# A change to a kernel

A Trainium2 kernel in raw Bass. Each change is traced through the code before it is run; then its result is given, and at the end why.

## The inputs

The reference program's inputs, by name, type and shape:

~~~text
L0_attn_a_hidden_states: float32 [2, 512, 512]
L0_attn_a_q_codes: int32 [512, 4096]
L0_attn_a_q_scales: float32 [4, 4096]
L0_attn_a_k_codes: int32 [512, 1024]
L0_attn_a_k_scales: float32 [4, 1024]
L0_attn_a_v_codes: int32 [512, 1024]
L0_attn_a_v_scales: float32 [4, 1024]
L0_attn_a_o_codes: int32 [4096, 512]
L0_attn_a_o_scales: float32 [32, 512]
L0_attn_b_Wq: float32 [512, 512]
L0_attn_b_Wk: float32 [512, 128]
L0_attn_b_Wv: float32 [512, 128]
L0_attn_b_Wo: float32 [512, 512]
L0_ffn_gate_w: float32 [8, 512]
L0_ffn_lora_A: float32 [8, 64, 512]
L0_ffn_lora_B: float32 [8, 512, 64]
~~~

## The kernel

This version passes the check below. Parts that the changes do not touch are left out, as marked.

~~~python
from contextlib import ExitStack
import numpy as np
import concourse.bass as bass
from concourse import mybir
F32 = mybir.dt.float32
F16 = mybir.dt.float16
BF16 = mybir.dt.bfloat16
I32 = mybir.dt.int32
U32 = mybir.dt.uint32
ALU = mybir.AluOpType
ACT = mybir.ActivationFunctionType
AX = mybir.AxisListType.X
P = 128
B, S, D = 2, 512, 512
TOK = B * S
NT = TOK // P
ST = S // P
KT = D // P
EPS = 1e-5
A_HEADS, KV_HEADS, A_HD = 32, 8, 128
GROUP = A_HEADS // KV_HEADS
B_HEADS, B_HD = 32, 16
B_ST = 4 * B_HD
B_VD = B_HD + 1
# ... lines 25 to 54 left out
RING = [("q", 2), ("cc", 6), ("oo", 3),
# ... lines 56 to 63 left out
TAIL_BANK = {3: 6, 4: 5, 5: 1, 6: 6, 7: 4}
T_OFF = {0: 0, 1: S, 3: S + 3 * P, 2: 2 * S}
LN_BANK = {0: (0, 1, 0, 1, 6, 1, 6, 6), 2: (2, 3, 2, 3, 2, 3, 2, 3)}
XN_BANK = {1: (3, 2), 3: (4, 3)}
HALF = NT // 2
GATE_BANK = [(7, 4), (5, 7)]
MT_BANK = [2, 0]
PEAK_BANK = 5
CTX_BANK = 5
# ... lines 73 to 79 stand in the diff
EARLY = 5
B_MASK_W, B_MASK = 0, 2 * P
B_CONSTS = 3 * P
MAX_AT = 3 * B_HD
MAX_DN, MAX_W = 2.0 ** -15, -2.0 ** 15
LOADS = 10
LOTS = (("lora_a", "gate", "lora_b"), ("b_q", "b_kv", "b_o"))
WEIGHTS = LOTS[0] + LOTS[1]
W_COLS = {"lora_a": KT * EXPERTS * RANK, "lora_b": KT * D, "b_q": KT * D, "b_kv": KT * 2 * KV_HEADS * B_HD,
          "b_o": KT * D, "gate": KT * EXPERTS}
QUANT = ("q", "k", "v", "o")
QUANT_COLS = {"q": P, "k": P // 4, "v": P // 4, "o": P}
def set_place(q):
    return q % KV_HEADS, q // KV_HEADS
def step_bank(at):
    return 4 - 2 * (at % 2) if at < EARLY else 2 * (at % 2)
# ... lines 96 to 101 left out
def ring_holder(kind, k, place):
    i = ring_place(kind, k) - 4
    while i >= -28:
        held, back = RING[i % 28], i < 0
        before = held[0] in ("cc", "oo")
        if place == "start":
            there = not back and held[0] == "n"
        elif place == "first":
            there = held[0] == "n" if back else not before
        elif place == "last":
            there = back or held[0] != "n"
        elif place == "tail":
            there = held[0] != "n" if back else before
        else:
            there = True
        if there:
            return held[0], held[1], int(back)
        i -= 4
    return None
def build(nc, t_in, out):
    ctx = ExitStack()
    with ctx:
        def sb(name, shape, dt):
            return ctx.enter_context(nc.sbuf_tensor(name, shape, dt))
        def sem(name):
            return ctx.enter_context(nc.semaphore(name))
        banks = ctx.enter_context(nc.psum_tensor("bank", [P, 8, 512], F32))
        bank = [banks[:, i] for i in range(8)]
# ... lines 130 to 134 left out
        ident = sb("ident", [P, P], F32)
# ... lines 136 to 186 left out
        def sa(name, shape, dt):
            return a_ctx.enter_context(nc.sbuf_tensor(name, shape, dt))
# ... lines 189 to 200 left out
        wq_lo = sa("wq_lo", [P, KT, 512], F16)
        wkv_hi = sa("wkv_hi", [P, 2, KT, P], F16)
        wkv_lo = sa("wkv_lo", [P, 2, KT, P], F16)
        wo_hi = sa("wo_hi", [P, 2, GROUP, D], F16)
        wo_lo = sa("wo_lo", [P, 2, GROUP, D], F16)
# ... lines 206 to 209 left out
        q_hi = arena[:, 0:2048].bitcast(F16).rearrange("p (s n) -> p s n", s=8)
        q_lo = arena[:, 2048:4096].bitcast(F16).rearrange("p (s n) -> p s n", s=8)
        ctx_hi = arena[:, 4096:6144].bitcast(F16).rearrange("p (s n) -> p s n", s=8)
        ctx_lo = arena[:, 6144:8192].bitcast(F16).rearrange("p (s n) -> p s n", s=8)
        k_hi = arena[:, 8192:8704].bitcast(F16).rearrange("p (s n) -> p s n", s=B)
        k_lo = arena[:, 8704:9216].bitcast(F16).rearrange("p (s n) -> p s n", s=B)
        v_hi = arena[:, 9216:9728].bitcast(F16).rearrange("p (s n) -> p s n", s=B)
        v_lo = arena[:, 9728:10240].bitcast(F16).rearrange("p (s n) -> p s n", s=B)
        raw = {"lora_a": qcode_f.rearrange("p g n -> p (g n)"), "lora_b": qscale[:].rearrange("p g n -> p (g n)"),
               "gate": kvscale[:].rearrange("p i g n -> p (i g n)")[:, 0:W_COLS["gate"]],
               "b_kv": kvcode_f.rearrange("p i g n -> p (i g n)"), "b_q": ocode_f.rearrange("p g n -> p (g n)"),
               "b_o": oscale[:].rearrange("p g n -> p (g n)")}
# ... lines 222 to 224 left out
        qt_b = sb("qt_b", [P, B_HEADS // 2, TOK], F16)
        kt_b = sb("kt_b", [P, KV_HEADS, TOK], F16)
        bv = sb("bv", [P, NT, KV_HEADS * B_VD + P // GROUP - B_VD + 1], F32)
        ctx_b = sb("ctx_b", [P, NT, D], F32)
        hs = sb("hs", [P, 2, D], F32)
        mt_hi = sb("mt_hi", [P, 2, D], F16)
        mt_lo = sb("mt_lo", [P, 2, D], F16)
# ... lines 232 to 243 left out
        hidden = hidden_.enter_context(nc.sbuf_tensor("hidden", [P, NT, EXPERTS * RANK], F32))
        hidden_.close()
        stage = ExitStack()
        def staged(name, shape, dt):
            return stage.enter_context(nc.sbuf_tensor(name, shape, dt))
# ... lines 249 to 259 stand in the diff
        def key_bank(load):
            return bank[KEY_BANKS[load % 3]]
        def a_bank(i, s):
            return (s % 2, 0) if i == 3 else A_BANK[i]
        def a_rows(i, s):
# ... lines 265 to 274 left out
        w_scaled, whi_done, wlo_done = (sem(n) for n in ("w_scaled", "whi_done", "wlo_done"))
# ... lines 276 to 296 left out
        bq_ps, bkv_ps, bq_mul, bk_mul, bq_rot, bk_rot, bq_hi, bk_hi, bv_done, bq_lo, bk_lo = (
            sem(n) for n in ("bq_ps", "bkv_ps", "bq_mul", "bk_mul", "bq_rot", "bk_rot", "bq_hi", "bk_hi",
                             "bv_done", "bq_lo", "bk_lo"))
        bkept, zeros_done, stacks_set = (sem(n) for n in ("bkept", "zeros_done", "stacks_set"))
        d_mturn = [sem(f"d_mturn{c}") for c in range(2)]
        d_mrows = [[sem(f"d_mrows{c}{i}") for i in range(2)] for c in range(2)]
        d_q, d_k = ([sem(f"{n}{i}") for i in range(2)] for n in ("d_q", "d_k"))
        d_sel, bs_ps, bs_read, bsplit, bsplit_done, bk_ps, bexp, brden, bctxt_ps, bctxt, bctx_ps, bctx = (
            sem(n) for n in ("d_sel", "bs_ps", "bs_read", "bsplit", "bsplit_done", "bk_ps", "bexp", "brden", "bctxt_ps",
                             "bctxt", "bctx_ps", "bctx"))
# ... lines 307 to 323 left out
        def rows_landed(c, t):
            return 16 * (HALF * (c // 2) + t // 2 + 1)
        block = ctx.enter_context(nc.Block())
        N_CONST = 3
        @block.sync
        def _(sp):
            x_in = t_in["x"].rearrange("b s d -> (b s) d").rearrange("(t p) d -> p t d", p=P)
            sp.dma_start(scn, t_in["scales"]).then_inc(d_scale, 16)
            sp.dma_start(ident[:], t_in["ident"]).then_inc(d_ident, 16)
            for t in range(ST):
                sp.dma_start(x[:, t], x_in[:, t]).then_inc(d_x[t], 16)
            load_codes(sp, "q", 0)
            load_scales(sp, "q", 0)
            for dst, src in ((cos_a, "cos_a"), (sin_a, "sin_a"), (mask_f, "mask")):
                sp.dma_start(dst[:], t_in[src]).then_inc(d_const, 16)
            sp.dma_start(x[:, ST:NT, :], x_in[:, ST:NT, :]).then_inc(d_x[ST], 16)
            load_codes(sp, "o", 0)
            load_scales(sp, "o", 0)
            for dst, src in ((cos_b, "cos_b"), (sin_b, "sin_b")):
                sp.dma_start(dst[:], t_in[src]).then_inc(d_table, 16)
            sp.dma_start(sel_f[:], t_in["sel"]).then_inc(d_sel, 16)
            def turn_head(j, s, first):
                sp.wait_ge(plo_done, 32 * j + 4 * s + 4)
                if not (first and s < 2):
                    sp.wait_ge(ctx_ps, 8 * j + s - 1)
                sp.dma_start_transpose(p_turned[:, s % 2], p_row[:, s % 2].rearrange("p c n -> p (c n)")
# ... lines 350 to 352 left out
                    turn_head(j, s, j == 0)
            def turn_rows(c, t):
                sp.wait_ge(xt_done, NT * c + t + 1)
                sp.dma_start_transpose(xt[:, :, :, t * P:(t + 1) * P].rearrange("p i k n -> p (i k) n"),
# ... lines 357 to 389 stand in the diff
            for t in range(NT):
                sp.wait_ge(y_added, NT + B * ST + t + 1)
                sp.dma_start(o_out[:, t, :], x[:, t, :]).then_inc(d_out, 16)
            sp.wait_ge(d_out, 16 * NT)
        @block.gpsimd
        def _(pool):
# ... lines 396 to 402 left out
            def ln_rsqrt(c, t):
                pool.wait_ge(ln_stat, 3 * (NT * c + t) + 3)
                pool.tensor_tensor(rstd[:, t:t + 1], mv[:, t, 1:2], minus_half[:], ALU.pow).then_inc(ln_rstd, 1)
# ... lines 406 to 416 left out
            def deq_q(j, h, n):
                pool.wait_ge(q_code, j)
                pool.wait_ge(d_wscale["q"], 16 * j + 16)
                c = slice(h * P, (h + 1) * P)
# ... lines 421 to 502 left out
            ln_rsqrt(0, 0)
            ln_rsqrt(0, 1)
            first_product("k")
            ln_rsqrt(0, 2)
            ln_rsqrt(0, 3)
# ... lines 508 to 513 left out
            ln_rsqrt(0, ST)
            first_low("q2")
            rope_add(0, ("k", 0))
            ln_rsqrt(0, ST + 1)
# ... lines 518 to 520 left out
            ln_rsqrt(0, ST + 2)
# ... lines 522 to 524 left out
            ln_rsqrt(0, ST + 3)
# ... lines 526 to 534 left out
            def w_low(n, part, parts):
                pool.wait_ge(whi_done, WEIGHTS.index(n) + 1)
                w = W_COLS[n] // parts
                c = slice(part * w, (part + 1) * w)
                pool.tensor_tensor(w_lo[n][:, c], raw[n][:, c], w_hi[n][:, c], ALU.subtract).then_inc(wlo_done, 1)
            largest()
            ln_rsqrt(1, 0)
            ln_rsqrt(1, 1)
            w_low("lora_a", 0, 4)
            ln_rsqrt(1, 2)
            w_low("lora_a", 1, 4)
            w_low("lora_a", 2, 4)
            w_low("lora_a", 3, 4)
            w_low("gate", 0, 1)
            ln_rsqrt(1, ST - 1)
# ... lines 550 to 557 stand in the diff
                        pool.wait_ge(wfull_done, 2 * ph + t // HALF + 1)
                    pool.wait_ge(h_done, NT * ph + t + 1)
                    if t >= 2:
                        pool.wait_ge(mt_ps, 2 * NT * ph + t - 1)
                    pool.tensor_tensor(hs[:, t % 2].rearrange("p (e r) -> p e r", e=EXPERTS),
# ... lines 563 to 565 left out
                    if ph == 0 and t in between:
                        w_low(*between[t])
            pool.wait_ge(wlo_done, 9)
            pool.memset(m_stack[:].rearrange("p k c i n -> p (k c i n)").bitcast(F32), 0.0).then_inc(zeros_done, 1)
            pool.memset(max_dn[:], MAX_DN).then_inc(zeros_done, 1)
            pool.wait_ge(d_sel, 16)
            pool.tensor_tensor(sel[:], sel_f[:], one[:].broadcast_to([P, B_CONSTS]), ALU.mult).then_inc(zeros_done, 1)
            pool.memset(bv[:, :, 0:KV_HEADS * B_VD].rearrange("p t (h d) -> p t h d", d=B_VD)[:, :, :, B_HD:B_VD], 1.0
# ... lines 574 to 581 stand in the diff
            twice = float(np.full(2, MAX_W, np.float16).view(np.float32)[0])
            pool.memset(q_stack[:].rearrange("p i n -> p (i n)").bitcast(F32).rearrange(
                "p (g w) -> p g w", w=B_ST // 2)[:, :, MAX_AT // 2:], 0.0).then_inc(stacks_set, 1)
            pool.memset(k_stack[:].rearrange("p i n -> p (i n)").bitcast(F32).rearrange(
                "p (g w) -> p g w", w=B_ST // 2)[:, :, MAX_AT // 2:], twice).then_inc(stacks_set, 1)
            def keys_low(t):
                pool.wait_ge(bk_hi, t + 1)
                st = k_stack[:, t % 2].rearrange("p (h e a d) -> p h e a d", h=KV_HEADS, e=4, a=2)
# ... lines 590 to 596 left out
            def keys_rot(t):
                i2 = t % 2
                pool.wait_ge(bk_mul, t + 1)
                pool.tensor_tensor(rk1[:, i2], rk1[:, i2], rk2[:, i2], ALU.add).then_inc(bk_rot, 1)
            def queries_low(t):
                i2 = t % 2
                pool.wait_ge(bq_hi, t + 1)
                st = q_stack[:, i2].rearrange("p (h a e d) -> p h a e d", h=B_HEADS, a=2, e=2)
                pool.tensor_tensor(st[:, :, 1, 0], rq1[:, i2].rearrange("p (h d) -> p h d", d=B_HD), st[:, :, 0, 0],
                                   ALU.subtract).then_inc(bq_lo, 1)
            def b_split(q, c):
# ... lines 608 to 610 left out
                term = m_stack[:, q % 2, c].rearrange("p i (f n) -> p i f n", f=2)[:, :, :, MAX_AT:MAX_AT + 2]
                pool.wait_ge(bs_read, STEP_AT[(q,) + LAST_OF[c]] + 1)
                if q >= 2:
                    pool.wait_ge(d_mturn[c], 16 * (q - 1))
# ... lines 615 to 620 left out
            def b_keep(q, kt, loads):
                pool.wait_ge(bexp, LOADS * q + loads)
                home = GROUP * ((q + 1) % 2)
                block = pt[:, home:home + GROUP, T_OFF[kt]:T_OFF[kt] + P]
                pool.affine_select(block, block, [[0, GROUP], [1, P]], ALU.is_ge, 0.0, base=0, channel_multiplier=-1).then_inc(bkept, 1)
            for t in range(NT):
# ... lines 627 to 635 stand in the diff
                    b_split(0, 0)
            keys_low(NT - 1)
            b_split(1, 0)
            b_split(1, 1)
            for q in range(SETS):
                if q + 2 < SETS:
# ... lines 642 to 644 left out
                if q + 2 < SETS:
# ... lines 646 to 648 left out
            for t in range(NT):
                ln_rsqrt(3, t)
            weighted(1)
        @block.scalar
        def _(act):
            def ln_hi(c, t):
                act.wait_ge(xt_ps, NT * (c // 2) + t + 1)
                act.activation(xt_hi[:, :, t * P:(t + 1) * P],
                               bank[LN_BANK[c][t]][:].rearrange("p (k n) -> p k n", k=KT),
                               ACT.Copy, scale=X_UP).then_inc(xthi_done, 1)
            def row_hi(c, t):
# ... lines 660 to 662 left out
                act.activation(rows[:, t % 2, 0], bank[XN_BANK[c][t % 2]][:], ACT.Copy, scale=X_UP).then_inc(xthi_done, 1)
# ... lines 664 to 671 left out
            def first_codes(name):
# ... lines 673 to 677 left out
                else:
                    h = slice(int(name[1]) * P, (int(name[1]) + 1) * P)
# ... lines 680 to 683 left out
            def first_high(name):
# ... lines 685 to 691 left out
                else:
                    h = slice(int(name[1]) * P, (int(name[1]) + 1) * P)
                    hi, w = wq_hi[:, :, h], qcode_f[:, :, h]
                act.activation(hi, w, ACT.Copy).then_inc(first_hi, 1)
# ... lines 696 to 720 left out
            def rope_hi(j, name):
# ... lines 722 to 724 left out
                act.activation((k_hi if kind == "k" else q_hi)[:, i], rt1[:, u % 2], ACT.Copy).then_inc(rothi_done, 1)
            def v_high(j, b):
                act.wait_ge(proj_ps, 12 * j + V_AT[b] + 1)
                act.activation(v_hi[:, b], bank[ring_bank("v", b)][:], ACT.Copy, scale=PROJ_DN
                               ).then_inc(vhi_done, 1)
            def a_exps(j, s):
                n = 8 * j + s
                act.wait_ge(smax_done, 4 * n + 4)
                act.activation(shift[:, s % 2], smax[:, s % 2], ACT.Copy, scale=c_score[:, 1:2]
                               ).then_inc(shift_done, 1)
                act.wait_ge(shift_done, n + 1)
                for i in PROB_ORDER:
                    c = A_ORDER.index(i)
                    act.activation(a_rows(i, s), a_rows(i, s), ACT.Exp, bias=shift[:, s % 2, c:c + 1], scale=c_score[:, 0:1],
# ... lines 739 to 749 stand in the diff
                        f, part, c = i % 2, i // 2 % 2, i // 4
                        act.activation(pt[:, home + 2 * c + f, part * S:(part + 1) * S], ps, ACT.Exp,
                                       scale=c_score_b[:, 0:1]).then_inc(bexp, 1)
                    else:
                        f = i - 8
                        act.activation(pt[:, home + f:home + f + 3:2, 2 * S:TRI], ps.rearrange("p (c n) -> p c n", c=2),
# ... lines 756 to 762 stand in the diff
                    act.wait_ge(d_turned[s % 2], 64 * j + 16 * (s // 2))
                for i in PROB_ORDER:
                    c = A_ORDER.index(i)
                    act.activation(p_row[:, s % 2, HI_AT[i]:HI_AT[i] + P_STEP * i + 1:P_STEP], turned_back(i, s),
                                   ACT.Copy, scale=rden[:, s % 2, c:c + 1]).then_inc(phi_done, 1)
            def ctx_high(j, kind, s):
                act.wait_ge(ctx_ps, 8 * j + s + 1)
                act.activation(ctx_hi[:, s], bank[ring_bank(kind, s)][:], ACT.Copy, scale=1.0 / P_UP
# ... lines 771 to 861 left out
            def w_scale(n):
                i = WEIGHTS.index(n)
                act.wait_ge(invw_done[i // 3], 1)
                act.activation(raw[n], raw[n], ACT.Copy, scale=inv_w[:, i:i + 1]).then_inc(w_scaled, 1)
            def w_high(n):
                act.wait_ge(w_scaled, WEIGHTS.index(n) + 1)
                act.activation(w_hi[n][:], raw[n], ACT.Copy).then_inc(whi_done, 1)
# ... lines 869 to 881 left out
            beside = [(w, n) for n in LOTS[1] for w in (w_scale, w_high)]
            def m_high(m, src_scale):
                act.wait_ge(mt_ps, m + 1)
                act.activation(mt_hi[:, m % 2], bank[MT_BANK[m % 2]][:],
                               ACT.Copy, scale=src_scale).then_inc(mthi_done, 1)
            def gate_exp(ph, h):
                ts = slice(h * HALF, (h + 1) * HALF)
                act.wait_ge(dif_done, 2 * ph + h + 1)
                act.activation(ex[:, ts], dif[:, ts], ACT.Exp, scale=c_gate[:, 0:1]).then_inc(ex_done, 1)
            def h_out(ph, t):
                act.wait_ge(h_ps, NT * ph + t + 1)
                act.activation(hidden[:, t], bank[t % 2][:], ACT.Copy).then_inc(h_done, 1)
            def experts(ph):
                c = 1 + 2 * ph
                m0 = ph * 2 * NT
                for t in range(3):
                    h_out(ph, t)
                    row_hi(c, 5 + t)
                for t in range(3, NT - 1):
# ... lines 901 to 916 stand in the diff
                i2 = t % 2
                act.wait_ge(bk_mul, t + 1)
                act.activation(heads_v(bv, t), bank[6 + t % 2][:, P:2 * P].rearrange("p (h d) -> p h d", d=B_HD),
                               ACT.Copy, scale=PROJ_DN_B).then_inc(bv_done, 1)
                act.wait_ge(bq_rot, t + 1)
                if t >= 2:
                    act.wait_ge(d_q[t % 2], 16 * (t // 2))
                st = q_stack[:, i2].rearrange("p (h a e d) -> p h a e d", h=B_HEADS, a=2, e=2)
                rq = rq1[:, i2].rearrange("p (h d) -> p h d", d=B_HD).unsqueeze(2)
                act.activation(st[:, :, 0], rq.broadcast_to([P, B_HEADS, 2, B_HD]), ACT.Copy).then_inc(bq_hi, 1)
                act.wait_ge(bk_rot, t + 1)
                if t >= 2:
                    act.wait_ge(d_k[t % 2], 16 * (t // 2))
                st = k_stack[:, i2].rearrange("p (h e a d) -> p h e a d", h=KV_HEADS, e=4, a=2)
                rk = rk1[:, i2].rearrange("p (h d) -> p h d", d=B_HD).unsqueeze(2)
                act.activation(st[:, :, :, 0], rk.broadcast_to([P, KV_HEADS, 4, B_HD]), ACT.Copy).then_inc(bk_hi, 1)
# ... lines 933 to 938 left out
            for q in range(SETS + 2):
                if q < SETS:
                    b_exps(q, range(LOADS - 2))
                if 1 <= q <= SETS:
                    b_ctx_out(q - 1)
                if q < SETS:
# ... lines 945 to 956 left out
        def _(pe):
# ... lines 958 to 961 left out
            def ln_t(c, t):
# ... lines 963 to 965 left out
                for k in range(KT):
                    mm = pe.transpose(bank[LN_BANK[c][t]][:, k * P:(k + 1) * P],
                                      xn[:, t % 2, k * P:(k + 1) * P], ident[:])
                mm.then_inc(xt_ps, 1)
            def keep_busy(k, n):
                for _ in range(n):
                    pe.matmul(bank[k][:, 0:S - P], mask_w[:, 0:P], mask_w[:, 0:S - P], start=True, stop=True)
            pe.wait_ge(d_ident, 16)
            pe.wait_ge(amaxq_done, 4)
            pe.transpose(bank[2][0:4, 0:P], amax_q[:], ident[:]).then_inc(redq, 1)
# ... lines 976 to 984 left out
            def ring_wait(j, kind, k, place):
# ... lines 986 to 988 left out
                name, i, back = held
                if name in ("c", "cc"):
                    pe.wait_ge(ctx_done, 8 * (j - back - (name == "cc")) + i + 1)
                elif name in ("o", "oo"):
                    pe.wait_ge(o_added, NT * (j - back - (name == "oo")) + i + 1)
                elif name == "n":
                    pe.wait_ge(proj_read, 12 * (j - back + 1) + PROJ_AT[i] + 1)
                else:
                    pe.wait_ge(proj_read, 12 * (j - back) + PROJ_AT[name, i] + 1)
            def project(j, kind, s, place):
# ... lines 999 to 1012 left out
                if kind == "v":
                    for t in range(ST):
                        c0 = (b * ST + t) * P
                        for g in range(KT):
                            mm = three(o_ap[:, t * P:(t + 1) * P], xt_hi[:, g, c0:c0 + P], xt_lo[:, g, c0:c0 + P],
                                       wkv_hi[:, 1, g], wkv_lo[:, 1, g], g, KT)
                else:
                    for g in range(KT):
# ... lines 1021 to 1023 left out
                        mm = three(o_ap[:], a_hi, a_lo, xt_hi[:, g, cols], xt_lo[:, g, cols], g, KT)
                mm.then_inc(proj_ps, 1)
            def scores(j, s, first, zeros_to=None):
# ... lines 1027 to 1033 left out
                for i in A_ORDER:
# ... lines 1035 to 1048 left out
                    mm = pe.matmul(o_ap, q_lo[:, s, qs], k_hi[:, b, 0:w], start=False, stop=True)
                    if i != 0:
                        mm.then_inc(s_ps, 1)
            def a_pv(j, kind, s, ring_j, place):
# ... lines 1053 to 1058 left out
                for kt in range(ST):
# ... lines 1060 to 1067 left out
                    mm = pe.matmul(o_ap, v_lo[:, b, vs], hi, start=False, stop=(kt == ST - 1))
                mm.then_inc(ctx_ps, 1)
            def a_out(j, half, kind, t, ring_j, place):
# ... lines 1071 to 1074 left out
                pe.wait_ge(ctx_done, 8 * j + GROUP * (b + 1))
                ts = slice((t % ST) * P, (t % ST + 1) * P)
                for hh in range(GROUP):
                    mm = three(bank[ring_bank(kind, t)][:], ctx_hi[:, b * GROUP + hh, ts],
                               ctx_lo[:, b * GROUP + hh, ts], wo_hi[:, half, hh], wo_lo[:, half, hh], hh, GROUP)
                mm.then_inc(o_ps, 1)
            def tail_out(t, heads):
# ... lines 1082 to 1086 left out
                pe.wait_ge(ctx_done, 8 * j + GROUP * b + heads[-1] + 1)
                ts = slice((t % ST) * P, (t % ST + 1) * P)
                for hh in heads:
                    mm = three(bank[TAIL_BANK[t]][:], ctx_hi[:, b * GROUP + hh, ts], ctx_lo[:, b * GROUP + hh, ts],
                               wo_hi[:, 1, hh], wo_lo[:, 1, hh], hh, GROUP)
                if heads[-1] == GROUP - 1:
                    mm.then_inc(o_ps, 1)
# ... lines 1094 to 1203 left out
            def turn(m, src, ready, count):
                pe.wait_ge(ready, count)
                if m >= 2:
                    pe.wait_ge(mt_done, m - 1)
                bk = bank[MT_BANK[m % 2]]
                for k in range(KT):
                    mm = pe.transpose(bk[:, k * P:(k + 1) * P], src[:, k * P:(k + 1) * P], ident[:])
                mm.then_inc(mt_ps, 1)
            def second(m, name):
                wh = w_hi[name][:].rearrange("p (k n) -> p k n", k=KT)
                wl = w_lo[name][:].rearrange("p (k n) -> p k n", k=KT)
                pe.wait_ge(mt_done, m + 1)
                if m >= 2:
                    pe.wait_ge(y_added, m - 1)
                for k in range(KT):
                    ks = slice(k * P, (k + 1) * P)
                    mm = three(bank[y_bank(m)][:], mt_hi[:, m % 2, ks], mt_lo[:, m % 2, ks], wh[:, k], wl[:, k], k, KT)
                mm.then_inc(y_ps, 1)
            def wide(out_ap, t, name, n, ks=range(KT)):
                wh = w_hi[name][:].rearrange("p (k n) -> p k n", k=KT)
                wl = w_lo[name][:].rearrange("p (k n) -> p k n", k=KT)
                ts = slice(t * P, (t + 1) * P)
                for k in ks:
                    mm = three(out_ap, xt_hi[:, k, ts], xt_lo[:, k, ts], wh[:, k], wl[:, k], k, KT)
                return mm
            def experts(ph):
                c = 1 + 2 * ph
                m0, f0 = ph * 2 * NT, ph * NT
                if ph == 0:
                    pe.wait_ge(wlo_done, 5)
                    pe.wait_ge(o_added, NT * (KV_HEADS - 1) + 3)
                for t in range(NT):
                    if t == NT - 1 and ph == 0:
                        pe.wait_ge(redw[1], 3)
                        pe.transpose(bank[PEAK_BANK][:, P:P + 3], w_peaks[0:3], ident[0:3, 0:3]).then_inc(redw[1], 1)
# ... lines 1239 to 1241 left out
                    if t == NT - 3 and ph == 0:
                        pe.wait_ge(amaxw_done[1], 3)
                        pe.transpose(bank[PEAK_BANK][0:3, 0:P], amax_w[:, 3:6], ident[:]).then_inc(redw[1], 1)
# ... lines 1245 to 1250 left out
                    wide(bank[GATE_BANK[ph][t // HALF]][:, e0:e0 + EXPERTS], t, "gate", EXPERTS).then_inc(g_ps, 1)
# ... lines 1252 to 1257 left out
                if ph == 0:
                    pe.wait_ge(wlo_done, 9)
# ... lines 1260 to 1270 left out
            def b_mask(out_at):
                for n in range(2):
                    w = B_MASK_W + n * P
                    m = B_MASK + n * P // 2
                    for f in range(2):
                        rows = slice(f * P // 2, (f + 1) * P // 2)
                        mm = pe.matmul(out_at[f][:, n * P // 2:(n + 1) * P // 2], sel[rows, w:w + P],
                                       sel[rows, m:m + P // 2], start=False, stop=(n == 1))
                return mm
            def b_scores(q, c, i):
                j, b = set_place(q)
                at = STEP_AT[q, c, i]
                if j == 0 and i == 3 and c == 0:
                    for i2 in range(2):
                        pe.wait_ge(d_q[i2], 16 * ST // 2 * (b + 1))
                        pe.wait_ge(d_k[i2], 16 * ST // 2 * (b + 1))
                if at >= 2:
                    pe.wait_ge(bs_read, at - 1)
                pieces = {1: ((0, 1, 0), (1, 1, 2 * P)), 2: ((c, 2, P), (c, 0, 0)), 3: ((c, 3, 0),)}[i]
                for pair, ti, o in pieces:
                    for f in range(2):
                        rows = slice(f * P // 2, (f + 1) * P // 2)
                        pe.matmul(bank[step_bank(at) + f][:, o:o + (ti + 1) * P],
                                  qt_b[rows, 2 * j + pair, b * S + ti * P:b * S + (ti + 1) * P],
                                  kt_b[rows, j, b * S:b * S + (ti + 1) * P], start=True, stop=False)
                    mm = b_mask([bank[step_bank(at) + f][:, o + ti * P:o + (ti + 1) * P] for f in range(2)])
                mm.then_inc(bs_ps, 1)
            def b_keys(q, step):
                j, b = set_place(q)
                load = LOADS * q + 2 * step
                heads = range(2)
                out_at = [key_bank(load + f) for f in heads]
                if load >= 2:
                    pe.wait_ge(bexp, load - 1)
                if step in (0, 2):
                    pe.wait_ge(d_mrows[step // 2][q % 2], 32 * (q // 2 + 1))
                if load == 0:
                    pe.wait_ge(bs_read, EARLY)
                if step == 4:
                    pieces = ((0, 2, 0), (1, 2, 2 * P))
                else:
                    c = step // 2
                    pieces = ((c, 1, 0), (c, 3, 3 * P)) if step % 2 else ((c, 0, 0),)
                for c, kt, o in pieces:
                    for f in heads:
                        rows = slice(f * P // 2, (f + 1) * P // 2)
                        mm = pe.matmul(out_at[f][:, o:o + S - kt * P], kt_b[rows, j, b * S + kt * P:b * S + (kt + 1) * P],
                                       qt_b[rows, 2 * j + c, b * S + kt * P:(b + 1) * S], start=True, stop=True)
                mm.then_inc(bk_ps, 2)
            pe.wait_ge(wlo_done, 9 + 4 + 2)
            def project_q(t, first=True, last=True):
# ... lines 1322 to 1325 left out
                mm = wide(bank[t % 2][:], t, "b_q", D, range(0 if first else KT // 2, KT if last else KT // 2))
                if last:
                    mm.then_inc(bq_ps, 1)
            def project_kv(t):
# ... lines 1330 to 1333 left out
                wide(bank[6 + t % 2][:, 0:2 * P], t, "b_kv", 2 * P).then_inc(bkv_ps, 1)
# ... lines 1335 to 1342 left out
            b_scores(0, 0, 3)
            project_q(NT - 1, last=False)
            b_scores(0, 0, 2)
            b_scores(0, BOTH, 1)
            project_q(NT - 1, first=False)
            b_scores(0, 1, 3)
            b_scores(0, 1, 2)
            project_kv(NT - 1)
            b_scores(1, 0, 3)
            pe.wait_ge(bq_mul, NT)
            b_scores(1, 0, 2)
            pe.wait_ge(bs_read, EARLY)
            keep_busy(CTX_BANK, 4)
            b_scores(1, BOTH, 1)
            keep_busy(CTX_BANK, 6)
            b_scores(1, 1, 3)
            pe.wait_ge(bv_done, NT)
            b_keys(0, 0)
            b_scores(1, 1, 2)
            keep_busy(CTX_BANK, 3)
            b_keys(0, 1)
# ... lines 1364 to 1371 stand in the diff
                    rows = slice(hh * P // GROUP, (hh + 1) * P // GROUP)
                    mm = pe.matmul(bank[CTX_BANK][rows, kt * P:S], bv[:, b * ST + kt, j * B_VD:j * B_VD + P // GROUP],
                                   pt[:, GROUP * ((quad + 1) % 2) + hh, T_OFF[kt]:T_OFF[kt] + w], start=(kt == 0),
                                   stop=(kt == ST - 1))
                if kt == ST - 1:
# ... lines 1377 to 1442 stand in the diff
        def _(dve):
            def power_of_two(value, inv, c, red, done, largest, steps):
                dve.wait_ge(red, steps)
                dve.tensor_scalar(value[:, c], largest, 1e-30, None, ALU.max).then_inc(red, 1)
# ... lines 1447 to 1461 left out
            def ln_norm(c, t):
# ... lines 1463 to 1465 left out
                elif t >= 2:
                    dve.wait_ge(xt_ps, NT * (c // 2) + t - 1)
                dve.wait_ge(ln_rstd, i + 1)
                to = bank[XN_BANK[c][t % 2]][:] if c % 2 else xn[:, t % 2]
                dve.tensor_scalar(to, x[:, t], mv[:, t, 0:1], rstd[:, t:t + 1], ALU.subtract,
# ... lines 1471 to 1500 left out
            dve.tensor_scalar(diag_q[:], ident[0:4, 0:4], top_q[:, 0:1], None, ALU.mult).then_inc(top_done, 1)
# ... lines 1502 to 1537 left out
            def rope(j, name):
# ... lines 1539 to 1544 left out
                ps = bank[ring_bank(*name, isinstance(j, int) and j == 0)]
                dve.tensor_tensor(rt2[0:h, u % 2], ps[h:P], sin_a[h:P], ALU.mult)
                dve.tensor_tensor(rt2[h:P, u % 2], ps[0:h], sin_a[0:h], ALU.mult)
                dve.tensor_tensor(rt1[:, u % 2], ps[:], cos_a[:], ALU.mult).then_inc(proj_read, 1)
# ... lines 1549 to 1595 left out
            def w_factors(lot):
# ... lines 1597 to 1607 left out
                dve.tensor_tensor(c_score_b[:, 0:1], p["b_q"], p["b_kv"], ALU.mult).then_inc(chain, 1)
                dve.tensor_tensor(c_out_b[:], p["b_kv"], p["b_o"], ALU.mult).then_inc(chain, 1)
# ... lines 1610 to 1743 left out
            def step(ins):
# ... lines 1745 to 1749 left out
            def gate_choice(ph, h):
                ts = slice(h * HALF, (h + 1) * HALF)
                tiles = range(h * HALF, (h + 1) * HALF)
                dve.wait_ge(g_ps, NT * ph + (h + 1) * HALF)
# ... lines 1754 to 1766 left out
            def gate_weights(ph, h):
                ts = slice(h * HALF, (h + 1) * HALF)
# ... lines 1769 to 1774 left out
                dve.tensor_tensor(wfull[:, ts], chosen[:, ts, 0], chosen[:, ts, 1], ALU.add).then_inc(wfull_done, 1)
# ... lines 1776 to 1814 left out
            def rope_products(src, o1, o2, t):
# ... lines 1816 to 1819 left out
                for a in range(2):
                    sn = sin_b[:, t % ST, a].unsqueeze(1)
                    dve.tensor_tensor(v2[:, :, a], s4[:, :, 1 - a], sn.broadcast_to([P, heads, H2]), ALU.mult)
                return dve.tensor_tensor(o1.rearrange("p (h d) -> p h d", d=H2),
                                         src.rearrange("p (h d) -> p h d", d=H2),
# ... lines 1825 to 1838 stand in the diff
                dve.wait_ge(bs_ps, at + 1)
                if q >= 2 and (c, i) in ((0, 3), (1, 3)):
                    dve.wait_ge(bsplit_done, 2 * (q - 2) + 2)
                if i == 2:
                    dve.tensor_reduce(smax_b[:, q % 2, c, :, 2], two[:, :, P:4 * P], AX, ALU.max)
                    last = dve.tensor_reduce(smax_b[:, q % 2, c, :, 0], two[:, :, 0:P], AX, ALU.max)
                elif i == 1:
                    last = dve.tensor_reduce(smax_b[:, q % 2, :, :, 1].rearrange("p c f -> p f c"),
                                             two.rearrange("p f (c n) -> p f c n", c=2), AX, ALU.max)
                else:
                    last = dve.tensor_reduce(smax_b[:, q % 2, c, :, i], two, AX, ALU.max)
                last.then_inc(bs_read, 1)
            def rope_q(t):
                dve.wait_ge(bq_ps, t + 1)
                if t >= 2:
                    dve.wait_ge(bq_lo, t - 1)
# ... lines 1855 to 1869 left out
            b_max(0, 0, 3)
            b_max(0, 0, 2)
            b_max(0, BOTH, 1)
            rope_q(NT - 1)
            b_max(0, 1, 3)
            b_max(0, 1, 2)
            rope_k(NT - 1)
            for c, i in SET_STEPS:
                b_max(1, c, i)
# ... lines 1879 to 1882 left out
            def out_add(t):
                y_add(NT + t, t, c_out_b)
                dve.wait_ge(y_added, NT + t + 1)
                ln_stats(3, t)
# ... lines 1887 to 1898 stand in the diff
                    out_add(0)
                if q == SETS - 1:
                    out_add(1)
                    m_both(NT + 2)
                if q == SETS:
                    dve.wait_ge(bexp, LOADS * SETS)
# ... lines 1905 to 1983 left out
        "b_q": tiles(a["L0_attn_b_Wq"]), "b_o": tiles(a["L0_attn_b_Wo"]),
        "b_kv": tiles(np.concatenate([a["L0_attn_b_Wk"], a["L0_attn_b_Wv"]], axis=1)),
# ... lines 1986 to 1996 left out
~~~

## The check

Each version is built for the chip and then run in the instruction-level simulator with its race detector on. The run must end, and the outputs must be finite and agree with the reference within bounds. A version can fail by a data race, a semaphore race, a deadlock, NaN or inf, wrong values, a read of memory that it has not written, or a refusal by the build. The simulator fills memory that was never written with NaN and refuses most reads of bytes that still belong to an earlier tile.

## Change 1, to the kernel above

~~~diff
--- before.py
+++ after.py
@@ -73,7 +73,12 @@
 SETS = 2 * KV_HEADS
 BOTH = 2
 SET_STEPS = ((0, 3), (0, 2), (BOTH, 1), (1, 3), (1, 2))
-B_STEPS = [(_q, _c, _i) for _q in range(SETS) for _c, _i in SET_STEPS]
+CTX_STEPS = SETS - 3
+B_STEPS = [(_q, _c, _i) for _q in range(2) for _c, _i in SET_STEPS]
+for _q in range(SETS - 1):
+    B_STEPS += [(_q + 2, _c, _i) for _c, _i in SET_STEPS[:4] if _q + 2 < SETS]
+    B_STEPS += [(_q - 2, "ctx", 0)] if _q >= 2 else []
+    B_STEPS += [(_q + 2, _c, _i) for _c, _i in SET_STEPS[4:] if _q + 2 < SETS]
 STEP_AT = {step: i for i, step in enumerate(B_STEPS)}
 LAST_OF = {0: (BOTH, 1), 1: (1, 2)}
 KEY_BANKS = (4, 6, 7)
@@ -249,11 +254,10 @@
         rq1 = staged("rq1", [P, 2, D], F32)
         rq2 = staged("rq2", [P, 2, D], F32)
         rk1, rk2 = (hs[:, 1, c0:c0 + 2 * P].rearrange("p (i n) -> p i n", i=2) for c0 in (0, 2 * P))
+        k_stack = staged("k_stack", [P, 2, KV_HEADS * 2 * B_ST], F16)
         q_stack = staged("q_stack", [P, 2, B_HEADS * B_ST], F16)
-        k_stack = staged("k_stack", [P, 2, KV_HEADS * 2 * B_ST], F16)
         stage.close()
         pt = sb("pt", [P, 8, TRI], F32)
-        ctx_t = hs[:, 0]
         rden_b = sb("rden_b", [P, ST, GROUP], F32)
         m_stack = sb("m_stack", [P, 2, 2, ST, P], F16)
         m_turned = rows
@@ -357,33 +361,48 @@
                                        rows[:, t % 2].rearrange("p i n -> p (i n)")).then_inc(d_rows[t % 2], 16)
             for t in range(NT):
                 turn_rows(1, t)
-            def turn_stacks(t):
-                ts = slice(t * P, (t + 1) * P)
+            def turn_queries(t):
                 sp.wait_ge(bq_lo, t + 1)
-                sp.dma_start_transpose(qt_b[:, :, ts], q_stack[:, t % 2]).then_inc(d_q[t % 2], 16)
+                sp.dma_start_transpose(qt_b[:, :, t * P:(t + 1) * P], q_stack[:, t % 2]).then_inc(d_q[t % 2], 16)
+            def turn_keys(t):
                 sp.wait_ge(bk_lo, t + 1)
-                sp.dma_start_transpose(kt_b[:, :, ts], k_stack[:, t % 2]).then_inc(d_k[t % 2], 16)
+                sp.dma_start_transpose(kt_b[:, :, t * P:(t + 1) * P], k_stack[:, t % 2]).then_inc(d_k[t % 2], 16)
             def turn_max(q, c):
-                j, b = set_place(q)
                 sp.wait_ge(bsplit_done, 2 * q + c + 1)
                 if q >= 2:
                     sp.wait_ge(d_mrows[c][q % 2], 32 * (q // 2))
-                sp.dma_start_transpose(m_turned[:, q % 2, c].rearrange("p (i n) -> p i n", n=P), m_stack[:, q % 2, c].rearrange("p i n -> p (i n)")
-                                       ).then_inc(d_mturn[c], 16)
+                sp.dma_start_transpose(m_turned[:, q % 2, c].rearrange("p (i n) -> p i n", n=P),
+                                       m_stack[:, q % 2, c].rearrange("p i n -> p (i n)")).then_inc(d_mturn[c], 16)
+            def place_max(q, c):
+                j, b = set_place(q)
                 sp.wait_ge(d_mturn[c], 16 * (q + 1))
                 for f in range(2):
                     two = slice(f * P // 2 + MAX_AT, f * P // 2 + MAX_AT + 2)
                     sp.dma_start(qt_b[two, 2 * j + c, b * S:(b + 1) * S], m_turned[two, q % 2, c]
                                  ).then_inc(d_mrows[c][q % 2], 16)
             sp.wait_ge(stacks_set, 2)
-            for t in range(NT):
-                turn_stacks(t)
-                if t >= NT - 3:
-                    turn_max((t - NT + 3) // 2, (t - NT + 3) % 2)
+            for t in range(NT - 2):
+                turn_queries(t)
+                turn_keys(t)
+            turn_queries(NT - 2)
+            turn_max(0, 0)
+            place_max(0, 0)
+            turn_max(0, 1)
+            turn_keys(NT - 2)
+            place_max(0, 1)
+            turn_max(1, 0)
+            turn_queries(NT - 1)
+            place_max(1, 0)
             turn_max(1, 1)
+            turn_keys(NT - 1)
+            place_max(1, 1)
+            turn_max(2, 0)
             for q in range(2, SETS):
-                for c in range(2):
-                    turn_max(q, c)
+                turn_max(q, 1)
+                place_max(q, 0)
+                if q + 1 < SETS:
+                    turn_max(q + 1, 0)
+                place_max(q, 1)
             for t in range(NT):
                 turn_rows(3, t)
             o_out = out.rearrange("b s d -> (b s) d").rearrange("(t p) d -> p t d", p=P)
@@ -550,8 +569,7 @@
             for t in range(ST, NT):
                 ln_rsqrt(1, t)
                 w_low("lora_b", t - ST, 4)
-            between = {2 + i: ("b_q", i, 4) for i in range(4)}
-            between.update({6 + i: ("b_kv", i, 2) for i in range(2)})
+            between = {ST + i: ("b_q", i, 4) for i in range(4)}
             def weighted(ph):
                 for t in range(NT):
                     if t % HALF == 0:
@@ -574,8 +592,12 @@
                         ).then_inc(zeros_done, 1)
             pool.memset(bv[:, :, KV_HEADS * B_VD:], 0.0).then_inc(zeros_done, 1)
             weighted(0)
-            for t in range(ST):
-                ln_rsqrt(2, t)
+            ln_rsqrt(2, 0)
+            w_low("b_kv", 0, 2)
+            ln_rsqrt(2, 1)
+            w_low("b_kv", 1, 2)
+            ln_rsqrt(2, 2)
+            ln_rsqrt(2, 3)
             for t in range(ST, NT):
                 w_low("b_o", t - ST, 4)
                 ln_rsqrt(2, t)
@@ -627,9 +649,9 @@
                 queries_rot(t)
                 if t:
                     keys_low(t - 1)
-                keys_rot(t)
                 if t == NT - 1:
                     b_split(0, 1)
+                keys_rot(t)
                 queries_low(t)
                 if t == NT - 2:
                     pool.wait_ge(zeros_done, 5)
@@ -739,11 +761,14 @@
                                    accum_out=bank[3][:, SUMS_AT + c:SUMS_AT + c + 1]).then_inc(exp_done, 1)
             def b_exps(q, which):
                 home = GROUP * ((q + 1) % 2)
-                if q == 1:
-                    for i in range(2):
-                        act.wait_ge(d_q[i], 16 * HALF)
-                        act.wait_ge(d_k[i], 16 * HALF)
                 for i in which:
+                    if q == 1 and i == 0:
+                        act.wait_ge(bq_lo, NT)
+                        act.wait_ge(d_k[0], 16 * HALF)
+                    if q == 1 and i == 4:
+                        act.wait_ge(d_q[0], 16 * HALF)
+                        act.wait_ge(d_q[1], 16 * HALF)
+                        act.wait_ge(d_k[1], 16 * HALF)
                     act.wait_ge(bk_ps, LOADS * q + i + 1)
                     ps = key_bank(LOADS * q + i)
                     if i < 8:
@@ -756,7 +781,7 @@
                                        ACT.Exp, scale=c_score_b[:, 0:1]).then_inc(bexp, 1)
             def b_ctx_out(quad):
                 act.wait_ge(bctxt_ps, quad + 1)
-                act.activation(ctx_t, bank[CTX_BANK][:], ACT.Copy).then_inc(bctxt, 1)
+                act.activation(hs[:, quad % 2], bank[CTX_BANK][:], ACT.Copy).then_inc(bctxt, 1)
             def probs_high(j, s, first=False):
                 act.wait_ge(rden_done, 8 * j + s + 1)
                 if not (first and s < 2):
@@ -901,16 +926,13 @@
                     h_out(ph, t)
                     if t == 3:
                         gate_exp(ph, 0)
-                    if ph == 0 and t > HALF:
-                        w, n = beside[t - HALF - 1]
-                        w(n)
                 m_high(m0, PROJ_DN_B)
                 gate_exp(ph, 1)
                 h_out(ph, NT - 1)
                 for t in range(1, NT):
                     m_high(m0 + t, PROJ_DN_B)
-                    if ph == 0 and t < 5:
-                        w, n = beside[t + 1]
+                    if ph == 0 and t < NT - 1:
+                        w, n = beside[t - 1]
                         w(n)
             experts(0)
             def stack_high(t):
@@ -1364,8 +1386,10 @@
             def b_pv(quad, kt):
                 j, b = set_place(quad)
                 if kt == 0:
-                    if quad:
-                        pe.wait_ge(bctx, quad)
+                    if 0 < quad <= CTX_STEPS:
+                        pe.wait_ge(bctxt, quad)
+                    elif quad:
+                        pe.wait_ge(bctx, quad - CTX_STEPS)
                 pe.wait_ge(bkept, ST * quad + kt + 1)
                 w = S - kt * P
                 for hh in range(GROUP):
@@ -1377,66 +1401,72 @@
                     mm.then_inc(bctxt_ps, 1)
             def b_ctx_turn(quad):
                 pe.wait_ge(bctxt, quad + 1)
+                to = bank[CTX_BANK]
+                if quad < CTX_STEPS:
+                    at = STEP_AT[quad, "ctx", 0]
+                    pe.wait_ge(bs_read, at - 1)
+                    to = bank[step_bank(at)]
                 for t in range(ST):
-                    mm = pe.transpose(bank[CTX_BANK][:, t * P:(t + 1) * P], ctx_t[:, t * P:(t + 1) * P], ident[:])
+                    mm = pe.transpose(to[:, t * P:(t + 1) * P], hs[:, quad % 2, t * P:(t + 1) * P], ident[:])
                 mm.then_inc(bctx_ps, 1)
             for q in range(SETS + 2):
                 here = q < SETS
                 ahead2 = q + 2 < SETS
                 back = 1 <= q <= SETS
-                if ahead2:
-                    b_scores(q + 2, 0, 3)
                 if here and q:
                     b_keys(q, 0)
-                if q >= 2:
+                if q - 2 >= CTX_STEPS:
                     b_ctx_turn(q - 2)
-                if q == SETS - 2:
-                    pe.wait_ge(bs_read, len(B_STEPS))
-                    turn(NT, ctx_b[:, 0], bctx, KV_HEADS)
-                    turn(NT + 1, ctx_b[:, 1], bctx, KV_HEADS)
                 if q == SETS + 1:
                     second(NT + 3, "b_o")
                 if ahead2:
-                    b_scores(q + 2, 0, 2)
+                    b_scores(q + 2, 0, 3)
+                if back:
+                    b_pv(q - 1, 0)
                 if here and q:
                     b_keys(q, 1)
-                if back:
-                    b_pv(q - 1, 0)
                 if ahead2:
-                    b_scores(q + 2, BOTH, 1)
-                if here:
-                    b_keys(q, 2)
-                if q == SETS - 2:
-                    pe.wait_ge(wlo_done, 9 + 4 + 2 + 4)
-                    second(NT, "b_o")
+                    b_scores(q + 2, 0, 2)
                 if q == SETS - 1:
                     second(NT + 1, "b_o")
                 if back:
                     b_pv(q - 1, 1)
+                if here:
+                    b_keys(q, 2)
                 if ahead2:
-                    b_scores(q + 2, 1, 3)
-                if here:
-                    b_keys(q, 3)
-                if q == 0:
-                    keep_busy(CTX_BANK, 3)
+                    b_scores(q + 2, BOTH, 1)
                 if back:
                     b_pv(q - 1, 2)
                     b_pv(q - 1, 3)
+                if here:
+                    b_keys(q, 3)
+                if ahead2:
+                    b_scores(q + 2, 1, 3)
+                if q == 0:
+                    keep_busy(CTX_BANK, 3)
+                if 0 <= q - 2 < CTX_STEPS:
+                    b_ctx_turn(q - 2)
+                if q == SETS - 2:
+                    turn(NT, ctx_b[:, 0], bs_read, len(B_STEPS))
+                    turn(NT + 1, ctx_b[:, 1], bs_read, len(B_STEPS))
                 if ahead2:
                     b_scores(q + 2, 1, 2)
                 if here:
                     b_keys(q, 4)
+                if q == SETS - 2:
+                    pe.wait_ge(wlo_done, 9 + 4 + 2 + 4)
+                    second(NT, "b_o")
                 if q == 0:
                     keep_busy(CTX_BANK, 4)
                 if q == SETS - 1:
-                    turn(NT + 2, ctx_b[:, 2], bctx, KV_HEADS)
+                    turn(NT + 2, ctx_b[:, 2], bs_read, len(B_STEPS))
                 if q == SETS:
-                    turn(NT + 3, ctx_b[:, 3], bctx, KV_HEADS)
+                    turn(NT + 3, ctx_b[:, 3], bs_read, len(B_STEPS))
                     second(NT + 2, "b_o")
-            turn(NT + ST, ctx_b[:, ST], bctx, SETS)
+            turn(NT + ST, ctx_b[:, ST], bctx, SETS - CTX_STEPS)
             for t in range(ST, NT):
                 if t + 1 < NT:
-                    turn(NT + t + 1, ctx_b[:, t + 1], bctx, SETS)
+                    turn(NT + t + 1, ctx_b[:, t + 1], bctx, SETS - CTX_STEPS)
                 second(NT + t, "b_o")
             experts(1)
         @block.vector
@@ -1825,14 +1855,16 @@
                                          cs.broadcast_to([P, 2 * heads, H2]), ALU.mult)
             def b_ctx(quad):
                 j, b = set_place(quad)
-                ps = bank[CTX_BANK][:].rearrange("p (t h d) -> p t h d", t=ST, h=GROUP)
+                step = quad < CTX_STEPS
+                k = step_bank(STEP_AT[quad, "ctx", 0]) if step else CTX_BANK
+                ps = bank[k][:].rearrange("p (t h d) -> p t h d", t=ST, h=GROUP)
                 dve.wait_ge(bctx_ps, quad + 1)
                 dve.reciprocal(rden_b[:], ps[:, :, :, B_HD]).then_inc(brden, 1)
                 dve.wait_ge(brden, quad + 1)
                 dve.tensor_tensor(ctx_b[:, b * ST:(b + 1) * ST, j * GROUP * B_HD:(j + 1) * GROUP * B_HD].rearrange(
                                       "p t (h d) -> p t h d", d=B_HD),
                                   ps[:, :, :, 0:B_HD], rden_b[:].unsqueeze(3).broadcast_to([P, ST, GROUP, B_HD]),
-                                  ALU.mult).then_inc(bctx, 1)
+                                  ALU.mult).then_inc(bs_read if step else bctx, 1)
             def b_max(q, c, i):
                 at = STEP_AT[q, c, i]
                 two = banks[:, step_bank(at):step_bank(at) + 2]
@@ -1887,12 +1919,12 @@
             for q in range(SETS + 2):
                 ahead2 = q + 2 < SETS
                 if ahead2:
-                    b_max(q + 2, 0, 3)
+                    for c, i in SET_STEPS[:4]:
+                        b_max(q + 2, c, i)
                 if q >= 2:
                     b_ctx(q - 2)
                 if ahead2:
-                    for c, i in SET_STEPS[1:]:
-                        b_max(q + 2, c, i)
+                    b_max(q + 2, *SET_STEPS[4])
                 if q == SETS - 2:
                     m_both(NT)
                     m_both(NT + 1)
~~~

### Trace

1. Hunks in order.
- `B_STEPS` gains `(q, "ctx", 0)` entries; `CTX_STEPS` = 13.
- `k_stack` and `q_stack` swap places; `ctx_t` goes, and `hs[:, quad % 2]` replaces it.
- SP: `turn_stacks` and `turn_max` are split into queries, keys, turn and place, in a new order.
- Pool: `w_low` of `b_q` and `b_kv` come later; `b_split(0, 1)` goes before `keys_rot(7)`.
- ACT: set 1's waits are split over i=0 and i=4; `beside` runs at t=1..6.
- PE: `b_pv` waits, the bank of `b_ctx_turn`, the loop order, and `turn` counts on `bs_read`.
- DVE: `b_ctx` reads a step bank and increments `bs_read`; the loop order changes.

2. Step list. Sets 0 and 1 give indices 0..9. Then q=0..13 add five steps each and q=2..14 add one ctx each, so ctx 0..12 makes 13 entries and the length is 93. Index 91 is (15,1,2) and index 92 is ctx 12. PE issues four scores, `b_ctx_turn(q - 2)`, then (1,2). DVE runs `SET_STEPS[:4]`, `b_ctx(q - 2)`, `SET_STEPS[4]`. Both match the list at q=0 (no ctx), q=5 (ctx 3) and q=14 (ctx 12 alone). Every `bs_read` increment is from DVE, in list order.

3. Does the ctx transpose overwrite an unread bank? It waits `bs_read, at - 1`, so step at-2, the last holder of that bank pair, is read. DVE may be reading step at-1, which lies in the other pair. The next holder, at+2, waits `bs_read` at+1, which `b_ctx`'s final multiply supplies. The early banks 4/5 end at index 4, below any ctx step. Closed by the parity of `step_bank`.

4. `CTX_BANK`. `b_pv(quad, 0)` for quad 1..13 waits `bctxt, quad`: ACT has copied quad-1 out, and DVE no longer reads bank 5 for quads 0..12. At q=15, `b_ctx_turn(13)` waits bctxt 14 and writes bank 5; `b_pv(14, 0)` waits `bctx` 14-13=1, from `b_ctx(13)`. `b_pv(15, 0)` waits 2. The final `turn`s wait 3, the total for quads 13, 14 and 15. The counts hold.

5. `hs` slots. ACT writes slot quad%2 after `bctxt_ps` quad+1, fired in PE iteration quad+1. The transposes of quad-2, the slot's last readers, are in PE iteration quad, and the Trainium skill's TensorE page says matmuls complete in program order. Slot 1 also holds `rk1` and `rk2`: is `b_ctx_out(1)` too early? ACT first passed `d_k[1]` ≥ 64, which follows `bk_lo` 8, so `keys_low(7)` has read `rk1`; `rk2` was read before `bk_rot` 8, which ACT waited on. Later `weighted(1)` writes `hs` behind `h_done`, whose matmul follows the last ctx transposes on PE. No overlap is left.

6. `pt` over the staged buffers. Bytes: rq1 0-4096, rq2 4096-8192, k_stack slot 0 8192-10240, slot 1 10240-12288, q_stack 12288-20480. A `pt` row is 5120 bytes (TRI=1280). Set 1 has home 0. i=0: 0-2048; i=1: 5120-7168; i=2: 2048-4096; i=3: 7168-9216, which enters k_stack slot 0. The waits at i=0 are `bq_lo` 8, covering rq1 and rq2, and `d_k[0]` 64, covering slot 0 through tile 6. i=4 takes 10240-12288 (slot 1), and i=5 takes 15360-17408 (q_stack); before i=4 come both `d_q` and `d_k[1]`. Loads 8 and 9 come later on ACT. Each range is covered by its own wait.

7. `hidden` (8·512·4 = 16384 bytes) lies beneath the stage. Pool reads it in `weighted(0)` and memsets the stacks later. The swap changes no order here.

8. SP at the start: is there a cycle? `turn_max(0,0)` needs `b_split(0,0)`, which needs `bs_read` 3. `turn_max(0,1)` needs `bs_read` 5; PE reaches it after `project_q(7)`, DVE after `rope_q(7)` (`bq_lo` 6). Neither needs tile 6's key transpose. `b_split(0,1)` now precedes `keys_rot(7)`, and DVE does both maxima before `rope_k(7)`, so this agrees. ACT's stack for tile 7 waits for the key and query transposes of tile 5, already issued. `turn_max(1,0)` needs `bs_read` 8, after `keys_low(7)` on Pool; that needs `bk_hi` 8, available. `turn_keys(7)` sits behind `turn_max(1,1)`, needing `bs_read` 10. ACT's i=4 wait therefore resolves, since no `b_split(1, c)` waits on set 1's exps.

9. SP steady state, q=5: turn(5,1), place(5,0), turn(6,0), place(5,1). PE's `b_keys(5, 2)` waits for place(5,1), hence `b_split(6, 0)`, whose scores are in PE iteration 4. That split waits `d_mturn[0]` 80, from turn(4,0), long issued. Its place among the `b_keep` calls is left out, but those of set 4 need exps whose keys end in PE iteration 4. At q=15 the `q + 1 < SETS` test stops the lookahead.

10. Semaphore mixing. `d_mturn[c]` has one transpose in flight: place(q,c) waits 16(q+1) before turn(q+1,c). `d_mrows[c][i]`: turn(q,c) waits 32·(q//2), so place(q-2,c) has fully landed before place(q,c) is issued. The same wait protects `m_turned`. `qt_b` rows: place(q,0) follows `bsplit_done`, hence all pair 0 scores through (BOTH,1); place(q,1) follows (1,2). All transposes stay on SP, so the skill's DMA warning about two transposing streams is not met.

11. Weights. ACT's `beside[t - 1]` for t=1..6 covers all six. The low counts keep the order 9, then 4 (`b_q` at t=4..7), 2 (`b_kv`), 4 (`b_o`), so PE's waits at 15 and 19 still mean the same weights. Pool at t=4 waits `whi_done` 4, after `m_high(2)`, needing only hs tile 2. `ln_rsqrt(2,1)` now waits on `b_kv` high, after `m_high(4)`, and so on DVE's `m_low(2)`. Whether DVE asks for `ln_norm(2,1)` earlier is in lines left out. `ln_norm(2,1)` follows y tile 1, so a cycle would need `m_low(2)` behind it; the printed code shows nothing of the sort. `ln_rsqrt(2,4)` waits on `b_o` high, after `m_high(6)`: `turn(6)` needs mt_done 5, already needed for y tile 4. This is a residual risk only.

12. Tail, q=14. PE: ctx 12, then `turn(NT)` waits `bs_read` 93, supplied by DVE `b_ctx(12)` before its `m_both(NT)`. Banks 2 and 0 are free by then. All b=0 rows (quads 0..7) are in. DVE's `out_add(0)` needs `second(NT)`, now after `b_keys(14, 4)`, which depends on ACT's exps and `b_ctx_out(13)`, not on DVE. At q=15, `second(NT + 1)` comes after `b_pv(14, 0)`, whose `bctx` 1 DVE gives before `out_add(1)`. No cycle.

13. Loop order against ACT. `b_keys(q, 4)` waits for load 10q+6, and `b_ctx_out(q - 1)` needs `b_pv(q - 1, 3)`, issued earlier in the same PE iteration. The keys of steps 0..3 need no ctx copy of that iteration.

14. Weighing. No printed line yields a fault. The riskiest access is ACT's i=3 exp over k_stack slot 0, closed by `act.wait_ge(d_k[0], 16 * HALF)`. The unseen DVE order around the second-phase layer norm is the main doubt, which would appear as a hang. The forecast is a pass.

Verdict before the run: it passes the check (chance of passing: 85 in 100).

### Result

The version deadlocked.

~~~text
DeadlockException: Deadlock detected!
simulate(): machine quiescent with 49 timeline(s) still parked — deadlock:
  core 0 I-10191: parked on SemWait { wait: SyncWait { sync_type: semaphore, id: 215, ant_name: Some("bs_ps"), wait_mode: sem_ge_imm, wait_value: Some(30), wait_reg: None }, receive_overhead_ns: 11 }
  core 0 I-1386: parked on SemWait { wait: SyncWait { sync_type: semaphore, id: 216, ant_name: Some("bs_read"), wait_mode: sem_ge_imm, wait_value: Some(32), wait_reg: None }, receive_overhead_ns: 8 }
  core 0 I-2593: parked on SemWait { wait: SyncWait { sync_type: semaphore, id: 219, ant_name: Some("bk_ps"), wait_mode: sem_ge_imm, wait_value: Some(39), wait_reg: None }, receive_overhead_ns: 8 }
[cut]
~~~

## Trying a fix

In the printed part of the message, `bs_ps` 30 is DVE's wait in `b_max(5, 1, 3)`, index 29; `bs_read` 32 is Pool's `b_split(5, 1)`; `bk_ps` 39 is ACT's load 8 of set 3. The rest is cut.

The new ctx entries in `B_STEPS` raise `at`, yet only `b_scores` increments `bs_ps`; `b_ctx_turn` increments `bctx_ps`. Ctx 0 is index 24, so the scores through index 29 give 29, not 30. The thirtieth comes from `b_scores(5, 1, 2)`, index 31, which waits `bs_read` 30, supplied only by the blocked maximum.

The repair has to count scores alone in that DVE wait. `bs_read` already counts ctx steps, so its waits stand. Correcting the consumer leaves every other `bs_ps` and `bctx_ps` count alone.

~~~diff
--- before.py
+++ after.py
@@ -1869,5 +1869,5 @@
                 at = STEP_AT[q, c, i]
                 two = banks[:, step_bank(at):step_bank(at) + 2]
-                dve.wait_ge(bs_ps, at + 1)
+                dve.wait_ge(bs_ps, at + 1 - sum(s[1] == "ctx" for s in B_STEPS[:at]))
                 if q >= 2 and (c, i) in ((0, 3), (1, 3)):
                     dve.wait_ge(bsplit_done, 2 * (q - 2) + 2)
~~~

For index 29 the wait becomes 29, which `b_scores(5, 1, 3)` supplies; `bs_read` then reaches 30 and the last score of set 5 can go. At index 91 it becomes 80, the total of all scores, so no wait is loosened below its own score. The tail at q=14, where `turn` waits 93, and the left-out layer-norm and Pool orders are still unrun and could hide a second fault. The printed counts there agree, so a pass is likelier. Chance of passing: 80 in 100.

The patched version passed the check.

The run confirms that counting scores alone ends the cycle, and that nothing later hangs or fails in this check; it was not run on a chip. The patch cures the fault and gives up nothing of the change. "has to count scores alone" is too strong: incrementing `bs_ps` from ctx steps as well would also end the cycle. "still unrun" is false for the layer norm before these sets, `ln_rsqrt(2, t)` on Pool included: the failing run had passed it and reached set 3. The layer norm after them, `ln_rsqrt(3, t)`, was indeed unrun.

## Why change 1 failed

The rule that decides the case is that a wait whose count is a list position plus one stands for its own entry only if that entry and each one before it increment that semaphore once; where some do not, the count must leave them out. Otherwise the wait asks for a later increment, and it hangs where that increment needs the waiter, as at index 29; at indices 25 to 28 a later score still came. It comes from the code. The old kernel was safe because `B_STEPS` held only score steps, each ending in a `bs_ps` increment. The missing increment would hang a chip too (not run).

The trace in hindsight. Step 2 stopped short. It built the right list, then checked only one of the two semaphores indexed by it: "Every `bs_read` increment is from DVE, in list order." It left `bs_ps` unchecked. The unchanged line `dve.wait_ge(bs_ps, at + 1)`, set beside `mm.then_inc(bctx_ps, 1)`, shows one increment missing per ctx step. Running indices 24 to 31 by hand would have reached the cycle.

Step 3's parity argument holds for the banks, but it says nothing of whether DVE can get there. Step 9's trip at q=5 is never completed in the failing version: PE stops in iteration 3. Step 12's "supplied by DVE" for `bs_read` 93 and its "No cycle" hold only for the patched version, and step 14's "No printed line yields a fault" is false. Step 12 also misplaces one dependence: `b_keys(14, 4)` waits for `bexp` 147, which ACT gives before `b_ctx_out(13)`. The doubt it kept, about the second layer norm, was not the cause.

To carry over. When a change inserts a new kind of entry into a list whose index sets wait values, recount every semaphore compared with that index, on the producer's and the consumer's side, from the first new entry on.
